# A change to a kernel

A Trainium2 kernel in Tile for eight cores. Each change is traced through the code before it is run; then its result is given, and at the end why.

## The inputs

From the reference program:

~~~python
kernel_name = 'mk_adaln_d1_jaxref_r4_543b01'
~~~

The reference program's inputs, by name, type and shape, before any split over the cores:

~~~text
L0_attn_x: bfloat16 [8, 512, 256]
L0_attn_norm_w: bfloat16 [256]
L0_attn_W_in: bfloat16 [256, 1024]
L0_attn_conv_w: bfloat16 [512, 1, 4]
L0_attn_conv_b: bfloat16 [512]
L0_attn_W_x: bfloat16 [512, 96]
L0_attn_W_dt: bfloat16 [64, 512]
L0_attn_b_dt: bfloat16 [512]
L0_attn_A_log: bfloat16 [512, 16]
L0_attn_D_skip: bfloat16 [512]
L0_attn_W_out: bfloat16 [512, 256]
L0_ffn_Wg: bfloat16 [256, 8]
L0_ffn_gamma: bfloat16 [8, 256]
L0_ffn_beta: bfloat16 [8, 256]
L0_ffn_W1: bfloat16 [8, 256, 1024]
L0_ffn_b1: bfloat16 [8, 1024]
L0_ffn_W2: bfloat16 [8, 1024, 256]
L0_ffn_b2: bfloat16 [8, 256]
L0_c: bfloat16 [8, 256]
L0_wmod: bfloat16 [256, 1536]
~~~

## The kernel

This version passes the check below.

~~~python
from contextlib import ExitStack
import concourse.bass as bass
import concourse.tile as tile
from concourse import mybir
F32 = mybir.dt.float32
BF = mybir.dt.bfloat16
F16 = mybir.dt.float16
ALU = mybir.AluOpType
AF = mybir.ActivationFunctionType
PSUM = bass.MemoryType.PSUM
L, D, DIN, S, R, KC = 512, 256, 512, 16, 64, 4
NE, F = 8, 1024
NF = F // 128
NT = L // 128
ND = DIN // 128
NC = 8
RX = R + 2 * S
CORES = ("core_a", "core_b", "hbm")
def input_shard_spec():
    return {
        "L0_attn_x": (CORES, None, None),
        "L0_c": (CORES, None),
        "L0_ffn_W1": (CORES, None, None),
        "L0_ffn_gamma": (CORES, None),
        "L0_ffn_beta": (CORES, None),
        "L0_ffn_b1": (CORES, None),
    }
def kernel(tc, ins, outs):
    with ExitStack() as es:
        _body(tc, ins, outs[0], es)
def _body(tc, ins, out, es):
    nc = tc.nc
    V, A, G, PE, SP = nc.vector, nc.scalar, nc.gpsimd, nc.tensor, nc.sync
    es.enter_context(nc.allow_non_contiguous_dma(reason="small vectors"))
    W = es.enter_context(tc.tile_pool(name="w", bufs=1))
    K = es.enter_context(tc.tile_pool(name="k", bufs=2))
    K1 = es.enter_context(tc.tile_pool(name="k1", bufs=1))
    K3 = es.enter_context(tc.tile_pool(name="k3", bufs=3))
    DR = es.enter_context(tc.tile_pool(name="dr", bufs=2, space=bass.MemoryType.DRAM))
    PD = es.enter_context(tc.tile_pool(name="pd", bufs=2, space=PSUM))
    PB = es.enter_context(tc.tile_pool(name="pb", bufs=1, space=PSUM))
    PZ = es.enter_context(tc.tile_pool(name="pz", bufs=2, space=PSUM))
    PS = es.enter_context(tc.tile_pool(name="ps", bufs=2, space=PSUM))
    def pd(shape=(128, 4, 128), dt=F32):
        return PD.tile(list(shape), dt, name="pd", tag="pd")
    def ps(shape=(128, 4, 128), dt=F32):
        return PS.tile(list(shape), dt, name="ps", tag="ps")
    def pz(shape=(128, 4, 128), dt=F32):
        return PZ.tile(list(shape), dt, name="pz", tag="pz")
    w1g = W.tile([128, NE, 2 * F], BF, name="w1g")
    every = [W.tile([128, NC, D], BF, name="every%d" % t) for t in range(NT)]
    def after(ins, *prev):
        for q in prev:
            tc.add_manual_dep(ins.ins, q.ins.name, mybir.DependencyInfo(mybir.DependencyClass.NoSync, mybir.DependencyReason.DATA),
                              reason="table order")
        return ins
    state = {"set": None, "users": []}
    def use_set(name):
        p = after(A.preload_act_table_set(name), *state["users"])
        state["set"], state["users"] = p, []
    def in_set(ins):
        state["users"].append(after(ins, state["set"]))
    cc = es.enter_context(tc.collective(replica_groups=[list(range(NC))], shared_outs=[w1g[:]] + [e[:] for e in every], sems=1 + NT))
    use_set("silu_and_others")
    def load(shape, src, name, eng=SP, dt=BF, pool=W, tag=None):
        t = pool.tile(shape, dt, name=name, tag=tag or name)
        eng.dma_start(t[:], src)
        return t
    x_sb = W.tile([128, NT, D], BF, name="x_sb")
    xsrc = ins["L0_attn_x"][0].rearrange("(t p) d -> p t d", p=128)
    c_sb = load([128, 2], ins["L0_c"][0].rearrange("(k p) -> p k", p=128), "c_sb")
    wmod = W.tile([128, 2, 1536], BF, name="wmod")
    wms = ins["L0_wmod"].rearrange("(k p) m -> p k m", p=128)
    SP.dma_start(wmod[:, :, 0:512], wms[:, :, 0:512])
    SP.dma_start(x_sb[:, 0, :], xsrc[:, 0, :])
    w_in = load([128, 2, 2 * DIN], ins["L0_attn_W_in"].rearrange("(k p) m -> p k m", p=128), "w_in")
    nw = load([128, 2], ins["L0_attn_norm_w"].rearrange("(k p) -> p k", p=128), "nw", A)
    cw_in = load([128, ND, KC], ins["L0_attn_conv_w"].rearrange("(k p) o t -> p k (o t)", p=128), "cw_in", A)
    cbr = load([ND, 128], ins["L0_attn_conv_b"].rearrange("(k p) -> k p", p=128), "cbr")
    w_x = load([128, ND, RX], ins["L0_attn_W_x"].rearrange("(k p) m -> p k m", p=128), "w_x")
    w_dt = load([R, DIN], ins["L0_attn_W_dt"][:, :], "w_dt")
    bdr = load([ND, 128], ins["L0_attn_b_dt"].rearrange("(k p) -> k p", p=128), "bdr")
    al = load([128, ND, S], ins["L0_attn_A_log"].rearrange("(k p) s -> p k s", p=128), "al")
    SP.dma_start(x_sb[:, 1:, :], xsrc[:, 1:, :])
    w1 = load([128, 2, F], ins["L0_ffn_W1"][0].rearrange("(k p) f -> p k f", p=128), "w1")
    gam = load([128, 2], ins["L0_ffn_gamma"][0].rearrange("(k p) -> p k", p=128), "gam")
    bet = load([128, 2], ins["L0_ffn_beta"][0].rearrange("(k p) -> p k", p=128), "bet")
    b1 = load([1, F], ins["L0_ffn_b1"][:, :], "b1")
    dsk = load([128, ND], ins["L0_attn_D_skip"].rearrange("(k p) -> p k", p=128), "dsk")
    SP.dma_start(wmod[:, :, 512:], wms[:, :, 512:])
    w_out = load([128, ND, D], ins["L0_attn_W_out"].rearrange("(k p) m -> p k m", p=128), "w_out")
    wg = load([128, 2, NE], ins["L0_ffn_Wg"].rearrange("(k p) e -> p k e", p=128), "wg")
    b2 = load([NE, D], ins["L0_ffn_b2"][:, :], "b2")
    w2 = []
    def load_w2(tag):
        e = len(w2)
        w2.append(load([128, NF, D], ins["L0_ffn_W2"][e].rearrange("(k p) d -> p k d", p=128), "w2_%d" % e, tag=tag))
    for e in range(4):
        load_w2("w2_%d" % e)
    ones = W.tile([128, 128], F32, name="ones")
    V.memset(ones[:], 1.0)
    mhalf = W.tile([128, 3], F32, name="mhalf")
    V.memset(mhalf[:], -0.5)
    eps5 = W.tile([128, 1], F32, name="eps5")
    V.memset(eps5[:], 1e-5)
    eps6 = W.tile([128, 1], F32, name="eps6")
    V.memset(eps6[:], 1e-6)
    ind = W.tile([ND, ND, 128], BF, name="ind")
    G.affine_select(out=ind[:], in_=ones[0:ND, :].unsqueeze(1).to_broadcast([ND, ND, 128]), compare_op=ALU.is_equal, fill=0.0, base=0,
                    pattern=[[-1, ND], [0, 128]], channel_multiplier=1)
    inv = W.tile([1, 128], BF, name="inv")
    V.memset(inv[:], 1.0 / D)
    ident_f = W.tile([128, 128], F32, name="ident_f")
    G.affine_select(out=ident_f[:], in_=ones[:], compare_op=ALU.is_equal, fill=0.0, base=0, pattern=[[-1, 128]], channel_multiplier=1)
    ident = W.tile([128, 128], BF, name="ident")
    V.tensor_copy(ident[:], ident_f[:])
    xi = W.tile([128, ND, L + KC - 1], BF, name="xi")
    G.memset(xi[:, :, 0:KC - 1], 0.0)
    def diag(dst, col, n):
        G.affine_select(out=dst, in_=col.unsqueeze(2).to_broadcast([128, n, 128]), compare_op=ALU.is_equal, fill=0.0, base=0,
                        pattern=[[0, n], [-1, 128]], channel_multiplier=1)
    th_c = W.tile([128, 2], F32, name="th_c")
    in_set(A.activation(th_c[:], c_sb[:], AF.Tanh, scale=0.5))
    sc = W.tile([128, 2], F32, name="sc")
    V.scalar_tensor_tensor(sc[:], th_c[:], 1.0, c_sb[:], ALU.add, ALU.mult)
    scf = K1.tile([128, 2, 128], F32, name="scf", tag="ot")
    scr = W.tile([128, 4, 128], BF, name="scr")
    for k in range(2):
        V.tensor_scalar(scf[:, k, :], ones[:], sc[:, k:k + 1], 0.5, ALU.mult, ALU.mult)
    V.tensor_copy(scr[:, 0:2, :], scf[:])
    V.tensor_sub(scr[:, 2:4, :], scf[:], scr[:, 0:2, :])
    mod = W.tile([128, 4, D], F32, name="mod")
    def modrows(j):
        p = PB.tile([128, 512], F32, name="pacc" if j == 2 else "py")
        for k in range(4):
            PE.matmul(p[:], scr[:, k, :], wmod[:, k % 2, j * 512:(j + 1) * 512], start=(k == 0), stop=(k == 3))
        return p
    p = modrows(0)
    sa = W.tile([128, D], F32, name="sa")
    ca1 = W.tile([128, D], F32, name="ca1")
    V.tensor_scalar_add(ca1[:], p[:, D:], 1.0)
    A.copy(sa[:], p[:, 0:D])
    win = W.tile([128, 2, 2 * DIN], BF, name="win")
    nw32 = W.tile([128, 2], F32, name="nw32")
    V.tensor_copy(nw32[:], nw[:])
    for k in range(2):
        A.activation(win[:, k, :], w_in[:, k, :], AF.Copy, scale=nw32[:, k:k + 1])
    cdiag = W.tile([128, ND * KC, 128], BF, name="cdiag")
    diag(cdiag[:], cw_in[:].rearrange("p a b -> p (a b)"), ND * KC)
    Aneg = W.tile([128, ND, S], F32, name="Aneg")
    xnT = W.tile([128, 2, L], BF, name="xnT")
    hga = W.tile([128, NT, D], F32, name="hga")
    szg = W.tile([128, NT, ND, 128], BF, name="szg")
    xc = W.tile([128, NT, ND, 128], BF, name="xc")
    xd = W.tile([RX, L], BF, name="xd")
    dts, uTs = {}, {}
    tsl = lambda t: slice(t * 128, (t + 1) * 128)
    def pre_ln(t0, t1):
        n = t1 - t0
        mv = K.tile([128, 3, 2], F32, name="mv1")
        for t in range(t0, t1):
            st = K.tile([128, 6], F32, name="st1")
            V.bn_stats(st[:], x_sb[:, t, :])
            V.bn_aggr(mv[:, t - t0, :], st[:])
        rs = K.tile([128, 3], F32, name="rs1")
        V.tensor_scalar_add(rs[:, 0:n], mv[:, 0:n, 1], 1e-5)
        G.tensor_tensor(rs[:, 0:n], rs[:, 0:n], mhalf[:, 0:n], ALU.pow)
        yield
        ss = K.tile([128, 3], F32, name="ss1")
        for t in range(t0, t1):
            j = t - t0
            xh = K1.tile([128, D], F32, name="xh1")
            V.tensor_scalar(xh[:], x_sb[:, t, :], mv[:, j, 0:1], rs[:, j:j + 1], ALU.subtract, ALU.mult)
            V.tensor_mul(xh[:], xh[:], ca1[:])
            V.tensor_add(hga[:, t, :], xh[:], sa[:])
            sq = K1.tile([128, D], BF, name="sq1")
            A.activation(sq[:], hga[:, t, :], AF.Square, accum_out=ss[:, j:j + 1])
            yield
        V.tensor_scalar(ss[:, 0:n], ss[:, 0:n], 1.0 / D, 1e-5, ALU.mult, ALU.add)
        G.tensor_tensor(ss[:, 0:n], ss[:, 0:n], mhalf[:, 0:n], ALU.pow)
        for t in range(t0, t1):
            xn = K1.tile([128, D], BF, name="xn1")
            V.tensor_scalar_mul(xn[:], hga[:, t, :], ss[:, t - t0:t - t0 + 1])
            p = (pz if t else ps)([128, 2, 128], BF)
            for k in range(2):
                PE.transpose(p[:, k, :], xn[:, k * 128:(k + 1) * 128], ident[:])
            V.tensor_copy(xnT[:, :, tsl(t)], p[:])
            yield
    def proj_x(t, pool):
        p = pool()
        for k in range(ND):
            for j in range(2):
                PE.matmul(p[:, k, :], win[:, j, tsl(k)], xnT[:, j, tsl(t)], start=(j == 0), stop=(j == 1))
        return p
    def put_x(t, p):
        A.copy(xi[:, :, KC - 1 + t * 128:KC - 1 + (t + 1) * 128], p[:])
    def proj_z(t, pool):
        p = pool()
        for k in range(ND):
            for j in range(2):
                PE.matmul(p[:, k, :], win[:, j, DIN + k * 128:DIN + (k + 1) * 128], xnT[:, j, tsl(t)], start=(j == 0), stop=(j == 1))
        return p
    def conv(t, pool):
        p = pool()
        PE.matmul(p[:], cbr[:], ind[:], start=True, stop=False)
        for k in range(ND):
            for j in range(KC):
                PE.matmul(p[:, k, :], cdiag[:, k * KC + j, :], xi[:, k, t * 128 + j:t * 128 + j + 128], start=False, stop=(k == ND - 1 and j == KC - 1))
        return p
    def silu(dst, p):
        in_set(A.activation(dst, p[:], AF.Silu))
    def pre_dt(t):
        p = ps([RX, 128])
        for k in range(ND):
            PE.matmul(p[:], w_x[:, k, :], xc[:, t, k, :], start=(k == 0), stop=(k == ND - 1))
        yield
        V.tensor_copy(xd[:, tsl(t)], p[:])
        p = ps()
        PE.matmul(p[:], bdr[:], ind[:], start=True, stop=False)
        yield
        for k in range(ND):
            PE.matmul(p[:, k, :], w_dt[:, tsl(k)], xd[0:R, tsl(t)], start=False, stop=(k == ND - 1))
        p2 = ps([128, S])
        PE.matmul(p2[:], xd[:, tsl(t)], ident[0:RX, R:R + S], start=True, stop=True)
        crep = creps[t] = K.tile([128, S, 128], BF, name="crep")
        cd = DR.tile([S, 128], BF, name="cd")
        SP.dma_start(cd[:], xd[R + S:R + 2 * S, tsl(t)])
        SP.dma_start(crep[:], cd[:].unsqueeze(0).to_broadcast([128, S, 128]))
        yield
        bt = K1.tile([128, S], BF, name="bt")
        V.tensor_copy(bt[:], p2[:])
        xm = K1.tile([128, ND, 128], F32, name="xm")
        V.tensor_scalar_min(xm[:], p[:], 40.0)
        yield
        A.activation(xm[:], xm[:], AF.Exp)
        in_set(A.activation(xm[:], xm[:], AF.Ln, bias=ones[:, 0:1]))
        bd = bds[t] = K.tile([128, S, 128], BF, name="bd")
        diag(bd[:], bt[:], S)
        yield
        if t == 1:
            yield
            yield
        dt = dts[t] = K.tile([128, ND, 128], F32, name="dt")
        V.tensor_max(dt[:], p[:], xm[:])
        u = K1.tile([128, ND, 128], BF, name="u")
        V.tensor_mul(u[:], dt[:], xc[:, t])
        yield
        p = ps([128, ND, 128], BF)
        for k in range(ND):
            PE.transpose(p[:, k, :], u[:, k, :], ident[:])
        yield
        uTs[t] = K.tile([128, DIN], BF, name="uT")
        V.tensor_copy(uTs[t][:], p[:].rearrange("p k d -> p (k d)"))
        yield
    bds, creps = {}, {}
    hls, dAs, crs, pys, pds, hss, hcs = {}, {}, {}, {}, {}, {}, {}
    def exps(g):
        i, q = divmod(g, 4)
        t, k = divmod(i, ND)
        if q == 0:
            dAs[i] = K3.tile([128, S, 128], F16, name="dA")
        dA = dAs[i]
        for s in range(q * 4, q * 4 + 4):
            A.activation(dA[:, s, :], dts[t][:, k, :], AF.Exp, scale=Aneg[:, k, s:s + 1])
    def first(g):
        i, q = divmod(g, 4)
        t, k = divmod(i, ND)
        dA = dAs[i]
        if t == 0:
            V.memset(dA[:, q * 4:q * 4 + 4, 0:1], 0.0)
        elif q == 3:
            crs[i] = K.tile([128, S], BF, name="cr")
            V.tensor_mul(crs[i][:], dA[:, :, 0], hls[t - 1, k][:])
            V.memset(dA[:, :, 0:1], 0.0)
    def dbu(g):
        i, q = divmod(g, 4)
        t, k = divmod(i, ND)
        qs = slice(q * 4, q * 4 + 4)
        p = pds[g] = pd()
        PE.matmul(p[:], uTs[t][:, tsl(k)], bds[t][:, qs, :], start=True, stop=(t == 0))
        if t > 0:
            PE.matmul(p[:, :, 0], ident[:], crs[i][:, qs], start=False, stop=True)
    def scan(g):
        i, q = divmod(g, 4)
        t, k = divmod(i, ND)
        if q % 2 == 0:
            hss[g // 2] = K3.tile([128, 8, 128], BF, name="hs")
        hs = hss[g // 2]
        a = (q % 2) * 4
        V.tensor_tensor_scan(hs[:, a:a + 4, :].rearrange("p a b -> p (a b)"), dAs[i][:, q * 4:q * 4 + 4, :].rearrange("p a b -> p (a b)"),
                             pds[g][:].rearrange("p a b -> p (a b)"), 0.0, ALU.mult, ALU.add)
    def hmulc(m):
        i, q = divmod(m, 2)
        t, k = divmod(i, ND)
        hs = hss[m]
        if t < NT - 1:
            if q == 0:
                hls[t, k] = K.tile([128, S], BF, name="hl%d" % k)
            G.tensor_copy(hls[t, k][:, q * 8:q * 8 + 8], hs[:, :, 127])
        hc = hcs[m] = K3.tile([128, 8, 128], BF, name="hc")
        (V if m >= NG // 2 - 2 else G).tensor_mul(hc[:], hs[:], creps[t][:, q * 8:q * 8 + 8, :])
    def ysum(m):
        i, q = divmod(m, 2)
        t, k = divmod(i, ND)
        if k == 0 and q == 0:
            pys[t] = PB.tile([128, ND, 128], F32, name="py")
        py = pys[t]
        if q == 0:
            PE.matmul(py[:, k, :], ddiag[:, k, :], xc[:, t, k, :], start=True, stop=False)
        for s in range(8):
            PE.matmul(py[:, k, :], ident[:], hcs[m][:, s, :], start=False, stop=(q == 1 and s == 7))
    x1s, h2s, xes, cwTs, r2s = {}, {}, {}, {}, {}
    def rstd(var, eps, name):
        r = K.tile([128, 1], F32, name=name)
        in_set(A.activation(r[:], var, AF.Ln, bias=eps[:]))
        A.activation(r[:], r[:], AF.Exp, scale=-0.5)
        return r
    def post(t):
        yg = K1.tile([128, ND, 128], BF, name="yg")
        V.tensor_mul(yg[:], pys[t][:], szg[:, t])
        yield
        po = ps([128, D])
        for k in range(ND):
            PE.matmul(po[:], yg[:, k, :], w_out[:, k, :], start=(k == 0), stop=(k == ND - 1))
        yield
        x1 = K.tile([128, D], F32, name="x1")
        V.tensor_add(x1[:], po[:], hga[:, t, :])
        st = K1.tile([128, 6], F32, name="st2")
        mv = K.tile([128, 2], F32, name="mv2")
        V.bn_stats(st[:], x1[:])
        V.bn_aggr(mv[:], st[:])
        yield
        rs = rstd(mv[:, 1:2], eps5, "rs2")
        yield
        h2 = K1.tile([128, D], F32, name="h2")
        V.tensor_scalar(h2[:], x1[:], mv[:, 0:1], rs[:], ALU.subtract, ALU.mult)
        E2 = V
        E2.tensor_mul(h2[:], h2[:], cb1)
        E2.tensor_add(h2[:], h2[:], sb)
        yield
        p = ps([128, 2, 128])
        for k in range(2):
            PE.transpose(p[:, k, :], h2[:, tsl(k)], ident_f[:])
        st = K.tile([128, 6], F32, name="st3")
        mv = K.tile([128, 2], F32, name="mv3")
        V.bn_stats(st[:], h2[:])
        V.bn_aggr(mv[:], st[:])
        yield
        h2T = K1.tile([128, 2, 128], F32, name="h2T")
        V.tensor_copy(h2T[:], p[:])
        rs3 = rstd(mv[:, 1:2], eps6, "rs3")
        yield
        p = ps([128, NE])
        for k in range(2):
            PE.matmul(p[:], h2T[:, k, :], wg32[:, k, :], start=(k == 0), stop=(k == 1))
        xh3 = K1.tile([128, D], F32, name="xh3")
        V.tensor_scalar(xh3[:], h2[:], mv[:, 0:1], rs3[:], ALU.subtract, ALU.mult)
        xp = K1.tile([128, D], BF, name="xp")
        V.tensor_scalar_add(xp[:], xh3[:], 1.0)
        yield
        scs = K1.tile([128, NE], F32, name="scs")
        V.tensor_copy(scs[:], p[:])
        m8 = K.tile([128, 8], F32, name="m8")
        V.max(m8[:], scs[:])
        nm = K.tile([128, 1], F32, name="nm")
        V.tensor_scalar_mul(nm[:], m8[:, 0:1], -1.0)
        yield
        ex = K.tile([128, NE], F32, name="ex")
        A.activation(ex[:], scs[:], AF.Exp, bias=nm[:])
        yield
        sm = K.tile([128, 1], F32, name="sm")
        V.scalar_tensor_tensor(ex[:], scs[:], m8[:, 1:2], ex[:], ALU.is_ge, ALU.mult, accum_out=sm[:])
        V.reciprocal(sm[:], sm[:])
        cw = K.tile([128, NE], BF, name="cw")
        V.tensor_scalar_mul(cw[:], ex[:], sm[:])
        yield
        dg = K1.tile([128, NE, 128], BF, name="dg")
        diag(dg[:], cw[:], NE)
        p = ps([NE, 128])
        PE.matmul(p[:], cw[:], ident[:], start=True, stop=True)
        yield
        cwT = K.tile([NE, 128], BF, name="cwT")
        V.tensor_copy(cwT[:], p[:])
        xe = K.tile([128, 2, NE, 128], BF, name="xe")
        xes[t], cwTs[t], r2s[t] = xe, cwT, x1
        for q in range(2):
            pp = [ps(), ps()]
            for k in range(2):
                PE.matmul(pp[k][:], xp[:, tsl(k)], dg[:, q * 4:q * 4 + 4, :], start=True, stop=True)
            yield
            V.tensor_copy(xe[:, 0, q * 4:q * 4 + 4, :], pp[0][:])
            A.copy(xe[:, 1, q * 4:q * 4 + 4, :], pp[1][:])
            if q == 0:
                if t == 0:
                    cc.wait_inc(cc.sems[0], 16, acquire=[w1g[:]])
                moe_q.append(moe(t))
            yield
        G.tensor_mul(h2[:], h2[:], gb)
        G.tensor_add(x1[:], h2[:], x1[:])
        yield
    paccs, moe_q = {}, []
    def moe(t):
        pacc, xe = PB.tile([128, D], F32, name="pacc"), xes[t]
        def second(m, hb):
            e, q = divmod(m, 2)
            for j in range(4):
                ft = q * 4 + j
                PE.matmul(pacc[:], hb[:, j, :], w2[e][:, ft, :], start=False, stop=(e == NE - 1 and ft == NF - 1))
        def relu(m):
            hb = hbs[m] = K3.tile([128, 4, 128], BF, name="hb")
            A.activation(hb[:], pm.pop(m)[:], AF.Relu)
        pm, hbs, n = {}, {}, 2 * NE
        for m in range(n + 2):
            if m < n:
                e, q = divmod(m, 2)
                p = pm[m] = pz()
                for j in range(4):
                    ft = q * 4 + j
                    for k in range(2):
                        PE.matmul(p[:, j, :], w1g[:, e, k * F + ft * 128:k * F + (ft + 1) * 128], xe[:, k, e, :], start=(k == 0), stop=(k == 1))
            if 0 < m <= n:
                relu(m - 1)
            if m == 2:
                PE.matmul(pacc[:], cwTs[t][:], b2[:], start=True, stop=False)
            if m > 1:
                second(m - 2, hbs[m - 2])
            yield
        paccs[t] = pacc
        fin(t)
        yield
    def fin(t):
        ot = K1.tile([128, D], F32, name="ot")
        FE = V if t == NT - 1 else G
        V.tensor_mul(ot[:], paccs[t][:], gb)
        ob = K.tile([128, D], BF, name="ob")
        FE.tensor_add(ob[:], ot[:], r2s[t][:])
        cc.remote_dma_broadcast_einops(every[t][:], ob[:], remote_sem=cc.sems[1 + t], repeat="R p f -> S p R f")
    def put(t):
        cc.wait_inc(cc.sems[1 + t], 16, acquire=[every[t][:]])
        SP.dma_start(out[:, tsl(t), :].rearrange("r p d -> p r d"), every[t][:])
    sb, cb1, ga, gb = mod[:, 1, :], mod[:, 2, :], mod[:, 0, :], mod[:, 3, :]
    wg32 = W.tile([128, 2, NE], F32, name="wg32")
    def fold_m():
        gam32 = W.tile([128, 2], F32, name="gam32")
        V.tensor_copy(gam32[:], gam[:])
        bmg = W.tile([128, 2], F32, name="bmg")
        V.tensor_sub(bmg[:], bet[:], gam32[:])
        V.tensor_scalar_mul(bmg[:], bmg[:], 1.0 / D)
        mfold = W.tile([128, 2, 2, 128], BF, name="mfold")
        for kp in range(2):
            for k in range(2):
                if k == kp:
                    V.tensor_scalar(mfold[:, kp, k, :], ident_f[:], gam32[:, k:k + 1], bmg[:, k:k + 1], ALU.mult, ALU.add)
                else:
                    V.tensor_scalar_mul(mfold[:, kp, k, :], ones[:], bmg[:, kp:kp + 1])
        yield
        folds.append(mfold)
    folds = []
    def fold_w1():
        mfold = folds[0]
        w1m = K1.tile([128, 2, F], BF, name="w1m", tag="win_raw")
        for k in range(2):
            for hf in range(2):
                p = pz([128, 512])
                sl = slice(hf * 512, hf * 512 + 512)
                for kp in range(2):
                    PE.matmul(p[:], mfold[:, kp, k, :], w1[:, kp, sl], start=(kp == 0), stop=False)
                yield
                PE.matmul(p[:], inv[:], b1[:, sl], start=False, stop=True)
                yield
                if hf:
                    A.copy(w1m[:, k, sl], p[:])
                else:
                    V.tensor_copy(w1m[:, k, sl], p[:])
                yield
        cc.remote_dma_broadcast_einops(w1g[:], w1m[:].rearrange("p k f -> p (k f)"), remote_sem=cc.sems[0], repeat="R p f -> S p R f")
        load_w2("w1")
        yield
    def mod_rest():
        for j in (1, 2):
            p = modrows(j)
            A.copy(mod[:, 2 * j - 2:2 * j, :], p[:].rearrange("p (a d) -> p a d", a=2))
            yield
        V.tensor_scalar_add(cb1, cb1, 1.0)
    def clampgate(g):
        sg = K1.tile([128, D], F32, name="cgs", tag="xh3")
        V.tensor_scalar(sg[:], g, 0.0, 2.0, ALU.is_ge, ALU.mult)
        ab = K1.tile([128, D], F32, name="cga", tag="ot")
        V.scalar_tensor_tensor(ab[:], g, -1.0, g, ALU.mult, ALU.max)
        V.tensor_scalar_max(ab[:], ab[:], 0.25)
        V.scalar_tensor_tensor(g, sg[:], -1.0, ab[:], ALU.add, ALU.mult)
    def gates():
        for tag in ("wmod", "cdiag", "win"):
            load_w2(tag)
        clampgate(ga)
        yield
        clampgate(gb)
        yield
        for k in range(ND):
            V.tensor_mul(w_out[:, k, :], w_out[:, k, :], ga)
            yield
        V.tensor_copy(wg32[:], wg[:])
    def hga_rest(t):
        G.tensor_mul(hga[:, t, :], hga[:, t, :], ga)
        yield
        G.tensor_add(hga[:, t, :], hga[:, t, :], x_sb[:, t, :])
        yield
    def run(*gens):
        for g in gens:
            for _ in g:
                pass
    def chain(*gens):
        for g in gens:
            yield from g
    warm = W.tile([128, 512], BF, name="warm")
    V.memset(warm[:], 0.0)
    wp = pd()
    with tc.high_priority(offset=-3000):
        for _ in range(24):
            PE.matmul(wp[:], warm[:, 0:128], warm[:], start=True, stop=True)
    with tc.high_priority(offset=-250):
        run(mod_rest(), fold_m())
    dskb = W.tile([128, ND], BF, name="dskb")
    V.tensor_copy(dskb[:], dsk[:])
    ddiag = W.tile([128, ND, 128], BF, name="ddiag")
    diag(ddiag[:], dskb[:], ND)
    LA, NG = 6, 64
    run(pre_ln(0, 1))
    p = proj_x(0, ps)
    put_x(0, p)
    pc = conv(0, ps)
    silu(xc[:, 0], pc)
    pzz = proj_z(0, ps)
    silu(szg[:, 0], pzz)
    run(pre_ln(1, NT))
    for t in range(1, NT):
        put_x(t, proj_x(t, pz))
    use_set("natural_log_exp_and_others")
    in_set(A.activation(Aneg[:], al[:], AF.Exp))
    V.tensor_scalar_mul(Aneg[:], Aneg[:], -1.0)
    with tc.high_priority(offset=300):
        run(pre_dt(0))
    dbu(0)
    for g in range(LA):
        exps(g)
    pcs, pzs = {}, {}
    for t, pool in ((1, pz), (2, ps), (3, None)):
        pcs[t] = conv(t, pool or (lambda: PB.tile([128, ND, 128], F32, name="pacc")))
        pzs[t] = proj_z(t, pool or (lambda: PB.tile([128, ND, 128], F32, name="py")))
    E = mybir.EngineType
    es.enter_context(tc.manual_schedule(engines={E.PE, E.Activation, E.DVE, E.Pool}))
    use_set("silu_and_others")
    for t in range(1, NT):
        silu(xc[:, t], pcs[t])
    for t in range(1, NT):
        silu(szg[:, t], pzs[t])
    use_set("natural_log_exp_and_others")
    sides = [(1, gates()), (5, pre_dt(1)), (0, hga_rest(0)), (8, fold_w1()), (17, pre_dt(2)), (24, hga_rest(1)), (33, pre_dt(3)), (40, hga_rest(2)), (44, hga_rest(3))]
    post_q = iter(())
    credit = 0.0
    def step_side(g):
        while sides and sides[0][0] <= g:
            try:
                next(sides[0][1])
                return
            except StopIteration:
                sides.pop(0)
    def step_moe():
        while moe_q:
            try:
                next(moe_q[0])
                return
            except StopIteration:
                moe_q.pop(0)
    ne, nf = LA, 0
    def more_exps(n, cap):
        nonlocal ne
        while n and ne < min(cap, NG) and ne // 16 in dts and not (ne // 16 > 0 and ne // 16 not in uTs):
            exps(ne)
            ne += 1
            n -= 1
    def more_first(upto):
        nonlocal nf
        while nf < upto:
            first(nf)
            nf += 1
    for g in range(NG):
        ready = ne
        step_side(g)
        next(post_q, None)
        if 18 <= g < 24:
            next(post_q, None)
        if g + 1 < NG:
            if g >= 15 and nf < (g + 1) // 4 * 4 + 4:
                run(*([x[1] for x in sides[:1]] if (g + 1) // 16 not in uTs else []))
                more_exps(4, (g + 1) // 4 * 4 + 4)
                more_first((g + 1) // 4 * 4 + 4)
            dbu(g + 1)
        more_exps(1, g + LA + 1)
        more_first(ready if g > 12 else g + 1)
        scan(g)
        if g % 3 == 2:
            more_exps(1, g + LA + 1)
        if g < 16:
            step_side(g)
        next(post_q, None)
        if g % 2:
            hmulc(g // 2)
            if g >= 3:
                m = g // 2 - 1
                ysum(m)
                if m % 8 == 7:
                    run(post_q)
                    post_q = post(m // 8)
        credit += 1.05
        while credit >= 1:
            credit -= 1
            step_moe()
    run(post_q)
    step_moe()
    step_moe()
    ysum(NG // 2 - 1)
    post_q = post(NT - 1)
    n = 0
    while next(post_q, 1) != 1:
        n += 1
        if n % 3:
            step_moe()
    while moe_q:
        step_moe()
    for t in range(NT):
        put(t)
~~~

## The check

Each version is built for the chip and then run in the instruction-level simulator with its race detector on. The run must end, and the outputs must be finite and agree with the reference within bounds. A version can fail by a data race, a semaphore race, a deadlock, NaN or inf, wrong values, a read of memory that it has not written, or a refusal by the build. The simulator fills memory that was never written with NaN and refuses most reads of bytes that still belong to an earlier tile. Tile gives a tile its slot at its first write; tiles of one tag take their slots in the order in which the code first writes them, while other ready work may be reordered; a deadlock over slots is found when the kernel is built.

## Change 1, to the kernel above

~~~diff
--- before.py
+++ after.py
@@ -240,6 +240,7 @@
         if t == 1:
             yield
             yield
+            yield
         dt = dts[t] = K.tile([128, ND, 128], F32, name="dt")
         V.tensor_max(dt[:], p[:], xm[:])
         u = K1.tile([128, ND, 128], BF, name="u")
~~~

### Trace

1. The diff has one hunk. It adds a third `yield` under `if t == 1:` in `pre_dt`, before `dt = dts[t] = K.tile(...)`. No shape, operand, tag or semaphore is altered. What moves is where later work in `sides` is emitted. Tags involved are `ps` (2 slots), `pz`, `dt`, `u`, `uT`, `win_raw` and `w1`; the semaphore is `cc.sems[0]`.

2. `step_side` runs twice per g below 16 and once from 16 on. `gates()` has 6 yields: g=1, 2, 3 use them, and g=4 pops it. `pre_dt(1)` starts at g=5. Before the change it has 10 yields (g=5 to 9); now it has 11. `dt` and `u` move from the second step of g=8 to the first of g=9, the transposes to the second of g=9, and `uTs[1]` to the first step of g=10.

3. Does something read `dts[1]` or `uTs[1]` too early? `ne` starts at 6 and is g+7 after each trip, so it is 16 after g=9. At g=10, cap 17 asks for `exps(16)`, and `ne // 16 in dts` plus the `uTs` test must hold. The first `step_side(10)` precedes `more_exps(1, g + LA + 1)`, so `exps(16)` stays at g=10. `dbu(16)` comes at g=15, well after. Closed.

4. Does `first(19)` read unwritten columns of `dA`? From g=13 `more_first(ready)` only reaches what `ne` held at the start of the trip. At g=14 `ready` is 20, so `exps(16..19)` are emitted. `hls[0,0]` is filled by `hmulc(0)` and `hmulc(1)` at g=1 and 3. Closed.

5. Later sides: `hga_rest(0)` takes the second step of g=10 and the first of g=11. `fold_w1` begins at the second step of g=11; its steps 2 to 9 fill g=12 to 15, and 10 to 13 fall on g=16 to 19. The broadcast into `w1g` moves from g=18 to g=19. `post(0)` is installed at g=17 and takes three steps per g from 18, so its step 14, holding `cc.wait_inc(cc.sems[0], 16, acquire=[w1g[:]])`, is at g=22. The send is still earlier, with the same single wait and value. `load_w2("w1")` still follows every read of `w1`, and its index is still 7 after four initial loads and three in `gates`.

6. `pre_dt(2)` now steps at g=20 to 27 instead of 19 to 26. Its `dt` comes at g=25 and `uTs[2]` at g=27. `exps(32)`, formerly at g=26, is refused there and issued at g=27. Then `ne` is 33 after g=27, 34 after g=28, and 36 after g=29, where `g % 3 == 2` gives a second. At g=30 `ready` is 36, so `first(35)` has all sixteen `dA` slices. `dbu(32)` at g=31 has `uTs[2]` and `crs[8]`. Closed, with four trips to spare for `uTs[2]` and one for `crs[8]`.

7. Can two `ps` slots lock up? At g=21 `pre_dt(2)` writes its bias tile B, held until `V.tensor_max(dt[:], p[:], xm[:])` at g=25. `post(0)` writes its `cw` transpose at g=21; `p2` follows at g=22, then the pair `pp` at g=22. `p2` waits for `V.tensor_copy(cwT[:], p[:])`, which needs only older tiles. `pp[0]` waits for `bt` to read `p2`, and the other for `tensor_max`.

8. In strict code order on DVE, the copy of `pp[0]` at g=22 would precede `bt` at g=23, a cycle. Does strict order apply? Counting the earlier version: B at g=20, `tensor_max` at g=24, `pp[1]` at g=22, while the second `pp` copy on DVE at g=23 sits behind `pp[1]` on PE. Strict order would close a cycle there too, yet that version passes. The stated rule is that first writes of a tag keep code order while other ready work may move. By data alone, `bt`, `xm`, Ln and `tensor_max` need nothing from `post`, so no cycle exists. The definition of `manual_schedule` is not printed, and this leaves some doubt.

9. Other slots: `dt`, `uT`, `bd` and `crep` of t=2 replace those of t=0, whose last uses are emitted by g=15. `hga_rest(1)` moves to g=28 and 29, before `post(1)` from g=34. `pre_dt(3)` still starts at its threshold 33, so everything later is unchanged. `fold_w1` finishes with `pz` before `moe(0)` takes it at g=22.

10. No value or operand changes and every producer remains ahead of its reader. The riskiest new access is the `pp` pair against the held bias tile; it closes because `tensor_max` depends on nothing later in `ps`. A slot deadlock is the residual risk. The forecast is a pass.

Verdict before the run: it passes the check (chance of passing: 72 in 100).

### Result

The version deadlocked.

~~~text
concourse.bass_interp.DeadlockException: Deadlock detected!
Tile ps_1073 (needed by I-1075, InstMatmult from kernel.py::390) is waiting for a slot of tag 'ps' (without tag= or offset=, a tile's tag is its name) of pool 'ps' (bufs=2); all of that tag's slots are held by ps_1027, ps_1064.
If the tiles on a line above must be live at the same time, raise bufs= for their tag or give some of them another tag.
Core 0, ins I-1076, InstMatmult from kernel.py::390 deadlocked waiting for instruction I-1075, InstMatmult from kernel.py::390 to start in instruction I-1076
Core 0, ins I-1077, InstTensorCopy from kernel.py::392 deadlocked waiting for instruction I-1075, InstMatmult from kernel.py::390 to complete in instruction I-1077
Core 0, ins I-1078, InstTensorCopy from kernel.py::393 deadlocked waiting for instruction I-1076, InstMatmult from kernel.py::390 to complete in instruction I-1078
Core 0, ins I-1078, InstTensorCopy from kernel.py::393 deadlocked waiting for instruction I-1075, InstMatmult from kernel.py::390 to start in instruction I-1078
Core 0, ins I-1081, InstMatmult from kernel.py::281 deadlocked waiting for instruction I-1076, InstMatmult from kernel.py::390 to start in instruction I-1081
Core 0, ins I-1082, InstMatmult from kernel.py::283 deadlocked waiting for instruction I-1081, InstMatmult from kernel.py::281 to start in instruction I-1082
Core 0, ins I-1084, InstActivation from kernel.py::265 deadlocked waiting for instruction I-1078, InstTensorCopy from kernel.py::393 to start in instruction I-1084
Core 0, ins I-1085, InstActivation from kernel.py::265 deadlocked waiting for instruction I-1084, InstActivation from kernel.py::265 to start in instruction I-1085
Core 0, ins I-1086, InstActivation from kernel.py::265 deadlocked waiting for instruction I-1085, InstActivation from kernel.py::265 to start in instruction I-1086
Core 0, ins I-1087, InstActivation from kernel.py::265 deadlocked waiting for instruction I-108
~~~

## Trying a fix

`ps_1073` is `pp[0]` in `post(0)`. The numbering between it and the `pre_dt(2)` tiles fits `ps_1064` being `p2` and `ps_1027` the bias tile B. At g=22, `p2` is emitted before `pp`, while its reader, the `bt` copy, comes at g=23. The DVE copy I-1077 waits for I-1075 and stands ahead of `bt`: a cycle. Step 8 saw it but dismissed it wrongly: before the change `bt` came first at g=22, and `pp[1]` could reuse `pp[0]`'s slot after its copy. The third `yield` delayed `pre_dt(2)` by one trip. A repair must return one side step before g=19; g=16 suits, with `fold_w1` running. Advancing `bt` alone to the start of g=22 fails: `p2` waits for the `cwT` copy behind it. The printed message is cut.

~~~diff
--- before.py
+++ after.py
@@ -603,5 +603,5 @@
         if g % 3 == 2:
             more_exps(1, g + LA + 1)
-        if g < 16:
+        if g < 17:
             step_side(g)
         next(post_q, None)
~~~

The second step at g=16 takes `fold_w1` to its step 11, so steps 12 and 13 fall at g=17 and 18 and `pre_dt(2)` starts at g=19 as in the passing kernel. `bt` again precedes the `pp` copies. Every later side step keeps its old place. What remains different is confined to g=8 to 16, where `ps` serves only `pre_dt(1)` and `pz` only `fold_w1`; `uTs[1]` still precedes `exps(16)`. A hidden fault there is unlikely. Chance of passing: 93 in 100.

The patched version passed the check.

The run confirms the order that the patch restores in the simulator; the patched version was not run on a chip. It cures the fault and adds no wait: the third `yield` stays, while the delay it passed to `pre_dt(2)` is given up. "A repair must return one side step before g=19" is too strong: a second step at g=19 itself would also bring `bt` to the start of g=22.

## Why change 1 failed

The deciding line is `tc.manual_schedule(engines={E.PE, E.Activation, E.DVE, E.Pool})`. That it keeps code order on each listed engine is inferred, as its definition is not printed. The message shows such waits on PE (I-1081 for I-1076 to start) and on Activation (I-1084 for I-1078), but it is cut before any line for `bt`. On DVE, code order is all that can hold back `bt`, because the matmul of `p2` already has its slot. Before the change `bt` opened g=22, so one slot was left in which `pp[0]` and `pp[1]` could take turns.

On a chip. The build stops while the instructions are being ordered, so no program exists and nothing reaches a chip.

The trace in hindsight. Step 8 went wrong. It wrote down the exact cycle, then dismissed it on the ground that "other ready work may move". That licence was assumed to hold after a line that hands DVE, PE, Activation and Pool to `tc.manual_schedule`.

Its support was also false: it said strict order would lock the earlier version too. There the copy of `pp[0]` on DVE needs only `pp[0]` and frees its slot for `pp[1]`, which `A.copy` reads. The second round repeats this at g=22 and g=23, so strict order closes no cycle, and the passing result was no evidence against it.

Step 10 repeated the error by naming only the bias tile and `tensor_max`; the slot that mattered was `p2`'s, freed by `bt`. Step 7 had prepared this with a false clause, "the other for `tensor_max`": `pp[1]` can also take the slot that the copy of `pp[0]` frees. The trip counts in steps 2, 5 and 7 hold.

To carry over. When a `yield` shifts one generator against another under `manual_schedule` and both draw on the slots of one tag, list that tag's first writes and releasing reads in code order per engine. Check that each release that a new tile needs stands ahead, on its engine, of every instruction that waits for that slot, directly or through another engine, and run the same list on the passing version.
